# A change to a kernel

A Trainium2 kernel in raw Bass. Each change is traced through the code before it is run; then its result is given, and at the end why.

## The inputs

From the reference program:

~~~python
kernel_name = 'mk_conv_attn_hybrid_d2_conv_nchw128_r2_0a0b21'
~~~

The reference program's inputs, by name, type and shape:

~~~text
x: float32 [8, 64, 32, 32]
L0_conv_w_off1: float32 [18, 64, 3, 3]
L0_conv_b_off1: float32 [18]
L0_conv_w_dc1: float32 [64, 64, 3, 3]
L0_conv_g1: float32 [64]
L0_conv_beta1: float32 [64]
L0_conv_m1: float32 [64]
L0_conv_v1: float32 [64]
L0_conv_w_off2: float32 [18, 64, 3, 3]
L0_conv_b_off2: float32 [18]
L0_conv_w_dc2: float32 [64, 64, 3, 3]
L0_conv_g2: float32 [64]
L0_conv_beta2: float32 [64]
L0_conv_m2: float32 [64]
L0_conv_v2: float32 [64]
L1_attn_Wq: float32 [512, 64]
L1_attn_Wk: float32 [512, 64]
L1_attn_Wv: float32 [512, 64]
L1_attn_Wu: float32 [64, 512]
L1_attn_bu: float32 [64]
L1_ffn_gate_w: float32 [32, 64]
L1_ffn_gate_b: float32 [32]
L1_ffn_weight1: float32 [32, 65, 256]
L1_ffn_weight2: float32 [32, 257, 64]
~~~

## The kernel

This version passes the check below. Parts that the changes do not touch are left out, as marked.

~~~python
import concourse.bass as bass
from concourse import mybir
from contextlib import ExitStack
import numpy as np
F32 = mybir.dt.float32
F16 = mybir.dt.float16
BF16 = mybir.dt.bfloat16
I32 = mybir.dt.int32
U16 = mybir.dt.uint16
ALU = mybir.AluOpType
ACT = mybir.ActivationFunctionType
AX = mybir.AxisListType
NIMG, C, H, W = 8, 64, 32, 32
PAIRS = NIMG // 2
P = 128
PIX = H * W
TAPS = 9
NOFF = 2 * TAPS
PADR, PADC = 1, 1
HP, WP = H + 2 * PADR, W + 2 * PADC
BANK = 512
EPS_BN = 1e-5
REACH = 2
HALVES, HALF_ROWS = 2, H // 2
TILE_ROWS, TILE_COLS = 4, 8
# ... lines 26 to 37 left out
        self.tile_row, self.first, self.n = tile_row, first, n
def near_strips(h, ky):
    out = []
    for tile_row in range(TR):
        first = max(TILE_ROWS * tile_row - 2 * ky, HALF_ROWS * h)
# ... lines 43 to 47 left out
        strip.bank = 0 if room[0] >= strip.n else 1
        strip.at = HALF_ROWS * (strip.bank + 1) - room[strip.bank]
# ... lines 50 to 54 left out
def near_columns(c, kx):
    first = max(TILE_COLS * c - 2 * kx, 0)
# ... lines 57 to 97 left out
NEAR = Near()
# ... lines 99 to 101 left out
def weighted_pe(nc, pe, m, cv, count, tile_row, part, ky):
    if count >= RING:
        pe.wait_ge(cv.emptied, count - RING + 2)
    for col in (2 * part, 2 * part + 1):
        for j in range(4):
            for g in range(2):
                image = IMAGES[g][j]
                rows = slice(C * (image % 2), C * (image % 2) + C)
# ... lines 110 to 114 left out
def columns_pe(nc, pe, m, cv, count, h, tap, part, full=None):
    pe.wait_ge(cv.emptied, count - RING + 2)
    kx = tap % 3
    for col in (2 * part, 2 * part + 1) if full is None else (full,):
        first, n, skip = near_columns(col, kx) if full is None else (0, W, 0)
        for g in range(2):
            rows = group_rows(g, 1)
# ... lines 122 to 131 left out
def rows_pe(nc, pe, m, cv, count, tap, strips):
    pe.wait_ge(cv.emptied, count - RING + 2)
    ky = tap // 3
    for strip in strips:
        for g in range(2):
            rows = group_rows(g, 0)
# ... lines 138 to 144 left out
def clear_out(nc, pe, m, cv, h):
    for bank in range(PAIRS):
        if h:
            pe.wait_ge(cv.finished, bank + 1)
        nc.tensor.matmul(m.ps[:, bank, :], m.zeros[:, 0:P], m.zeros[:, :], start=True, stop=True,
                         skip_group_check=True)
def sampler_pe(nc, pe, m, cv):
# ... lines 152 to 166 left out
    def sample(s, strip, part):
# ... lines 168 to 171 left out
        for col in (2 * part, 2 * part + 1):
            first, width, skip = near_columns(col, kx)
# ... lines 174 to 190 left out
    for s in range(len(STEPS)):
        halves = [(strip, part) for strip in NEAR.strips[s // 3] for part in range(2)]
# ... lines 193 to 205 left out
def sampler_act(nc, act, m, cv):
    def pair(count, item):
        kind, s = item[0:2]
        for g in range(2):
            act.wait_ge(cv.filled, count + g + 1)
            bank = ring_bank(m, count + g)
            if kind == "w":
# ... lines 213 to 215 left out
                nc.scalar.copy(dst.rearrange("p a n -> p (a n)"), bank[:, 0:384]).then_inc(cv.emptied, 1)
# ... lines 217 to 237 left out
def sampler_dve(nc, dve, m, cv):
# ... lines 239 to 248 left out
    def weights(s, strip, g):
# ... lines 250 to 261 left out
        nc.vector.tensor_tensor(dst, hy, hx[:, :, r0:r0 + strip.n, :], ALU.mult).then_inc(cv.s_ready, 1)
# ... lines 263 to 277 left out
        self.tile_row, self.first, self.n, self.at = tile_row, HALF_ROWS * h, HALF_ROWS, 0
# ... lines 279 to 308 left out
def all_act(nc, act, m, cv):
    count, n = FIRST_ITEMS, 0
    for h in range(HALVES):
        for tap in range(TAPS):
# ... lines 313 to 323 left out
            for col in range(TC):
                if n:
                    act.wait_ge(cv.s_ready, 2 * n)
                for g in range(2):
                    act.wait_ge(cv.filled, count + 1)
                    nc.scalar.activation(m.hx[:, 0, g, 0:BANK], ring_bank(m, count), ACT.Abs).then_inc(cv.emptied, 1)
# ... lines 330 to 367 left out
def offsets_pe(nc, pe, m, cv):
    if cv.k:
        pe.wait_ge(m.convs[0].finished, 2 * PAIRS)
        for bank in range(4):
            nc.tensor.matmul(m.ps[:, bank, :], m.zeros[:, 0:P], m.zeros[:, :], start=True, stop=True,
                             skip_group_check=True)
# ... lines 374 to 376 left out
    for half in range(HALVES):
        for t in range(TAPS):
            r0 = PADR - 1 + t // 3 + half * HALF_ROWS
            for j in range(4):
                for g in range(2):
                    image = IMAGES[g][j]
                    rows = slice(C * (image % 2), C * (image % 2) + C)
# ... lines 384 to 395 left out
def offsets_act(nc, act, m, cv):
    for bank in range(4):
# ... lines 398 to 403 left out
    for kind, f, slot, part in NEAR.first_pairs:
        for g in range(2):
            act.wait_ge(cv.filled, count + 1)
            dst = m.y[:, g, slot, 2 * part:2 * part + 2, :]
            nc.scalar.copy(dst.rearrange("p a n -> p (a n)"), ring_bank(m, count)[:, 0:384]).then_inc(cv.emptied, 1)
            count += 1
def offsets_dve(nc, dve, m, cv):
    for bank in range(4):
        o = m.off32[:, bank, :]
        dve.wait_ge(cv.off_ready, 2 * bank + 1)
        nc.vector.tensor_reduce(m.abs_max[:, bank:bank + 1], o, AX.X, ALU.max, apply_absolute_value=True
                                ).then_inc(cv.max_ready, 1)
        if bank == 3:
            dve.wait_ge(cv.max_ready, 4)
            nc.vector.tensor_reduce(m.abs_max[:, 4:5], m.abs_max[:, 0:4], AX.X, ALU.max).then_inc(cv.max_ready, 1)
        dve.wait_ge(cv.off_ready, 2 * bank + 2)
        dve.wait_ge(cv.max_ready, bank + 1)
# ... lines 421 to 455 left out
HEADS, WINDOW, TQ = 8, 32, 32
HG = 2
H4 = HEADS // HG
KEYS = TQ + WINDOW
TILES = P // TQ
BLOCKS = PIX // P
EPS_LN = 1e-5
STATS = 2 * PIX // P
MASK_SCALE, MASKED = 32768.0, -65504.0
# ... lines 465 to 470 left out
def norm_pe(nc, pe, m, ln, beside):
    for pr in range(PAIRS):
        if ("turn", pr) in beside:
            beside["turn", pr]()
        pe.wait_ge(ln.tokens_ready, ln.tokens_before + pr + 1)
        if pr >= 2:
            pe.wait_ge(ln.centred, pr - 1)
        for b in range(PIX // P):
            last = nc.tensor.transpose(m.ps[:, 4 * (pr % 2) + b // 4, b % 4 * P:(b % 4 + 1) * P],
                                       m.tokens[:, pr, b * P:(b + 1) * P], m.identity[:, :])
        last.then_inc(ln.turned, 1)
    for pr in range(PAIRS):
        if ("back", pr) in beside:
            beside["back", pr]()
        pe.wait_ge(ln.scaled, pr + 1)
        if pr >= 2:
            pe.wait_ge(ln.normed, pr - 1)
        for b in range(PIX // P):
            last = nc.tensor.transpose(m.ps[:, 4 * (pr % 2) + 2 + b // 4, b % 4 * P:(b % 4 + 1) * P],
                                       ln.xt[pr][:, b, :], m.identity[:, :])
        last.then_inc(ln.back_in_psum, 1)
def norm_act(nc, act, m, ln, beside):
# ... lines 493 to 499 left out
    for stage in range(PAIRS + 1):
# ... lines 501 to 503 left out
        if pr < PAIRS:
            act.wait_ge(ln.squares_summed, pr + 1)
            nc.scalar.activation(ln.rstd[:, pr, :], ln.squares[:, pr, :], ACT.Sqrt, bias=m.eps_ln[:, 0:1],
                                 scale=1.0 / C).then_inc(ln.std_ready, 1)
# ... lines 508 to 514 left out
def norm_dve(nc, dve, m, ln):
# ... lines 516 to 529 left out
    def variance(pr):
        dve.wait_ge(ln.squared, pr + 1)
        nc.vector.tensor_reduce(ln.squares[:, pr, :].rearrange("p (b a) -> p b a", a=2),
                                ln.square[:, pr % 2, :, :].rearrange("p b (a c) -> p b a c", a=2), AX.X, ALU.add
# ... lines 534 to 545 left out
def norm_pool(nc, pool, m, ln):
    for pr in range(PAIRS):
        pool.wait_ge(ln.rstd_ready, pr + 1)
# ... lines 549 to 755 stand in the diff
CHUNKS = PIX // P
MH = HID // P
# ... lines 758 to 761 left out
def experts_pe(nc, pe, m, ex):
    def logits(group):
        pe.wait_ge(ex.ln.normed, 2 * group + 2)
        pe.wait_ge(ex.ln.centred, 3 + group)
        for half in range(2):
            for pr in (2 * group, 2 * group + 1):
                last = nc.tensor.matmul(m.ps[2 * EXPERTS * (pr % 2):2 * EXPERTS * (pr % 2 + 1), 4 * group + half, :],
                                        m.w_gate[:, :], ex.ln.xh[pr][:, half * BANK:(half + 1) * BANK],
                                        start=True, stop=True)
        last.then_inc(ex.logits_in_psum, 1)
    norm_pe(nc, pe, m, ex.ln, {("back", PAIRS - 1): lambda: logits(0)})
    logits(1)
    for g in range(GROUPS):
        pe.wait_ge(ex.picked, g + 1)
        for q in range(2):
# ... lines 777 to 779 left out
            last.then_inc(ex.pt_in_psum, 1)
    pe.wait_ge(ex.ln.scaled, PAIRS)
    pe.wait_ge(ex.pt_ready, 2 * GROUPS)
# ... lines 783 to 793 left out
        last = nc.tensor.transpose(m.ps[0:C, POOLED_TURNED, g * P:(g + 1) * P], ex.pooled_rows[:, g * C:(g + 1) * C],
                                   m.identity[:, :])
# ... lines 796 to 798 left out
    for e in range(EXPERTS):
        q, k = divmod(e, SIDE)
        last = nc.tensor.matmul(m.ps[ROWS * k:ROWS * (k + 1), HIDDEN_BANKS[q // 2], q % 2 * HID:(q % 2 + 1) * HID],
                                ex.pooled[0:C + 1, e, :], ex.w1[0:C + 1, e, :], start=True, stop=True,
                                skip_group_check=True)
# ... lines 804 to 822 left out
        last = nc.tensor.transpose(m.ps[0:C, ANSWER_TURNED[q // 4], q % 4 * P:(q % 4 + 1) * P],
                                   ex.answer_rows[:, q * C:(q + 1) * C], m.identity[:, :])
# ... lines 825 to 827 left out
        last = nc.tensor.transpose(m.ps[:, ANSWERS, g * C:(g + 1) * C], ex.answer[0:C, g * P:(g + 1) * P],
                                   m.identity[0:C, 0:C])
    last.then_inc(ex.answers_in_psum, 1)
    pe.wait_ge(ex.answer_sb, 1)
    for pr in range(PAIRS):
        if pr >= 2:
            pe.wait_ge(ex.joined, 2 * (pr - 1))
        for half in range(2):
            for image in range(2):
                b = 2 * pr + image
                rows = slice(EXPERTS * (b % PER_GROUP), EXPERTS * (b % PER_GROUP + 1))
# ... lines 839 to 843 left out
def experts_act(nc, act, m, ex):
# ... lines 845 to 849 left out
    def exponentials(g):
        act.wait_ge(ex.gate_max, g + 1)
        nc.scalar.activation(ex.pick[:, g, :], ex.pick[:, g, :], ACT.Exp, bias=ex.neg_max[:, g:g + 1],
                             accum_out=ex.gate_sum[:, g:g + 1]).then_inc(ex.gate_exp, 1)
# ... lines 854 to 857 left out
    for g in range(GROUPS):
        for q in range(2):
            act.wait_ge(ex.pt_in_psum, 2 * g + q + 1)
            nc.scalar.copy(ex.pt[:, 4 * q:4 * q + 4, g * P:(g + 1) * P],
                           m.ps[:, 4 * g + q, :].rearrange("p (c n) -> p c n", c=4)).then_inc(ex.pt_ready, 1)
    for r in range(0, EXPERTS // (2 * SIDE), 2):
        act.wait_ge(ex.hidden_in_psum, r + 1)
        nc.scalar.copy(ex.hidden_rows[:, r, :], m.ps[:, HIDDEN_BANKS[r], :]).then_inc(ex.hidden_copied[0], 1)
# ... lines 866 to 869 left out
def experts_dve(nc, dve, m, ex):
# ... lines 871 to 906 left out
    nc.vector.tensor_tensor(ex.answers[:, :, :], m.ps[:, ANSWERS, 0:GROUPS * C].rearrange("p (g c) -> p g c", g=GROUPS),
                            ex.w2_bias.unsqueeze(1).to_broadcast([P, GROUPS, C]), ALU.add).then_inc(ex.answer_sb, 1)
    for pr in range(PAIRS):
        for half in range(2):
            cols = slice(half * BANK, (half + 1) * BANK)
            dve.wait_ge(ex.spread, 2 * pr + half + 1)
            nc.vector.tensor_tensor(m.tokens[:, pr, cols], m.tokens[:, pr, cols],
                                    m.ps[:, 4 + 2 * (pr % 2) + half, :], ALU.add).then_inc(ex.joined, 1)
class Memory:
    pass
def program(nc, a, out):
    ctx = ExitStack()
    with ctx:
        def sb(name, shape, dt=F32):
            return ctx.enter_context(nc.sbuf_tensor(name, shape, dt))
        def sem(name):
            return ctx.enter_context(nc.semaphore(name))
        m = Memory()
        m.ps = ctx.enter_context(nc.psum_tensor("banks", [P, 8, BANK], F32))
        m.sel = sb("sel", [P, 17, P], F16)
        m.identity = sb("identity", [P, P])
# ... lines 928 to 936 left out
        m.s_all = s_buffer[:, 0:ALL_SLOTS * 2 * BANK].rearrange("p (s g n) -> p s g n", s=ALL_SLOTS, g=2)
        m.tokens = sb("tokens", [P, PAIRS, PIX])
# ... lines 939 to 946 left out
        far = sb("far", [1, 6])
        far_flag = sb("far_flag", [1, 2], I32)
        m.b_off = sb("b_off", [P, 2])
        eps_bn = sb("eps_bn", [P, 1])
# ... lines 951 to 956 left out
        off_buffer = sb("off", [P, TAPS * PIX], BF16)
        m.off = off_buffer[:, :].rearrange("p (t n) -> p t n", t=TAPS)
        m.convs = convs
        m.x_loaded = [sem(f"x_loaded{i}") for i in range(PAIRS)]
        m.conv1_loaded, w_off_loaded = sem("conv1_loaded"), sem("w_off_loaded")
# ... lines 962 to 968 stand in the diff
            cv.w_off = sb(f"w_off{k}", [P, TAPS, NOFF])
            cv.w_dc = sb(f"w_dc{k}", [P, TAPS, C])
            cv.off_in_psum = sem(f"c{k}_off_in_psum")
            cv.max_ready = sem(f"c{k}_max_ready")
# ... lines 973 to 979 left out
            cv.scratch = nc.dram_tensor(f"offsets{k}_dram", (HALVES, 2, 3, 4, NOFF, BANK), BF16, kind="Internal").ap()
# ... lines 981 to 988 left out
        def finish0_act(act, h, strips_done):
            act.wait_ge(convs[0].sampled, strips_done)
            for pr in range(PAIRS):
                dst = convs[1].src[:, pr, :].rearrange("p (r c) -> p r c", c=WP)
                nc.scalar.activation(dst[:, PADR + HALF_ROWS * h:PADR + HALF_ROWS * (h + 1), PADC:PADC + W],
                                     m.ps[:, pr, :].rearrange("p (r c) -> p r c", c=W), ACT.Relu,
                                     bias=bn_shift[:, 0:1], scale=bn_inv[:, 0:1]).then_inc(convs[0].finished, 1)
        def finish0_dve(dve, h, strips_done):
            pass
        def finish1_dve(dve, h, strips_done):
            dve.wait_ge(convs[1].sampled, strips_done)
            for pr in range(PAIRS):
                src = convs[0].src[:, pr, :].rearrange("p (r c) -> p r c", c=WP)
                nc.vector.scalar_tensor_tensor(
                    m.tokens[:, pr, BANK * h:BANK * (h + 1)].rearrange("p (r c) -> p r c", c=W),
                    m.ps[:, pr, :].rearrange("p (r c) -> p r c", c=W), bn_inv[:, 1:2],
                    src[:, PADR + HALF_ROWS * h:PADR + HALF_ROWS * (h + 1), PADC:PADC + W],
                    ALU.mult, ALU.add).then_inc(convs[1].finished, 1)
        def finish1_act(act, h, strips_done):
            for pr in range(PAIRS):
                act.wait_ge(convs[1].finished, PAIRS * h + pr + 1)
                tok = m.tokens[:, pr, BANK * h:BANK * (h + 1)]
                nc.scalar.activation(tok, tok, ACT.Relu, bias=bn_shift[:, 1:2]).then_inc(at.ln.tokens_ready, 1)
        convs[0].finish_act, convs[0].finish_dve = finish0_act, finish0_dve
        convs[1].finish_act, convs[1].finish_dve = finish1_act, finish1_dve
        at = Attention()
        hx_all = y_buffer[:, 9216:15360]
        hat_all = hy_buffer[:, 0:3072]
# ... lines 1017 to 1033 stand in the diff
        at.ln.xh = [at.xh[:, pr, WINDOW:WINDOW + PIX] for pr in range(PAIRS)]
        at.ln.xt = [hx_all[:, 2048 + pr * PIX:2048 + (pr + 1) * PIX].rearrange("p (b n) -> p b n", n=P)
                    for pr in range(PAIRS)]
        ex.ln.xh = [src0[:, pr * PIX:(pr + 1) * PIX] for pr in range(PAIRS)]
        ex.xt = src1[:, 0:4096].rearrange("p (c r n) -> p c r n", c=CHUNKS, r=PAIRS)
        ex.ln.xt = [ex.xt[:, :, pr, :] for pr in range(PAIRS)]
        norm_stats = sb("norm_stats", [P, 3, PAIRS, STATS])
        for ln in (at.ln, ex.ln):
            ln.mean, ln.squares, ln.rstd = (norm_stats[:, k, :, :] for k in range(3))
            ln.square = s_all[:, 1024:3072].rearrange("p (s b n) -> p s b n", s=2, n=P)
        for name, ln in (("at", at.ln), ("ex", ex.ln)):
            ln.tokens_ready = sem(name + "_tokens_ready")
            ln.tokens_before = PAIRS if ln is at.ln else 0
# ... lines 1047 to 1057 left out
        at.g_in_psum = sem("at_g_in_psum")
        at.g_ready = sem("at_g_ready")
        at.xw_in_psum = sem("at_xw_in_psum")
        at.xw_ready = sem("at_xw_ready")
        at.scores_in_psum = sem("at_scores_in_psum")
        at.shifted = sem("at_shifted")
        at.probs_ready = sem("at_probs_ready")
        at.pt_in_psum = sem("at_pt_in_psum")
        at.pt_ready = sem("at_pt_ready")
        at.z_in_psum = sem("at_z_in_psum")
        at.z_ready = sem("at_z_ready")
# ... lines 1069 to 1085 stand in the diff
        ex.w2 = [off_buffer[:, :].bitcast(F32)[:, k * EXPERTS * C:(k + 1) * EXPERTS * C].rearrange(
            "p (e c) -> p e c", e=EXPERTS) for k in range(MH)]
        ex.w2_bias = y_all[:, 8576:8640]
        ex.pick = hx_all[:, 0:2048].rearrange("p (g n) -> p g n", g=GROUPS)
        ex.rest = hx_all[:, 2048:4096].rearrange("p (g n) -> p g n", g=GROUPS)
        ex.pt = hx_all[:, 4096:6144].rearrange("p (c n) -> p c n", c=CHUNKS)
        ex.pooled = hat_all[:, 0:1024].rearrange("p (e b) -> p e b", e=EXPERTS)
        ex.pooled_rows = hat_all[:, 1024:1152]
        ex.hidden_rows = src0[:, 0:2048].rearrange("p (r n) -> p r n", r=4)
        ex.hidden = src0[:, 2048:4096].rearrange("p (r a k b) -> p r a k b", r=4, a=2 * MH, k=SIDE)
        ex.answer_rows = hat_all[:, 1152:1664]
        ex.answer = hat_all[:, 1664:1920]
        ex.answers = y_all[:, 8448:8576].rearrange("p (g n) -> p g n", g=GROUPS)
        ex.top = sb("top", [P, GROUPS, 2, TOPK])
        ex.neg_max = sb("neg_max", [P, GROUPS])
        ex.gate_sum = sb("gate_sum", [P, GROUPS])
# ... lines 1102 to 1104 left out
        ex.pt_in_psum = sem("ex_pt_in_psum")
        ex.pt_ready = sem("ex_pt_ready")
# ... lines 1107 to 1125 left out
        ex.pooled_turned = sem("ex_pooled_turned")
        ex.hidden_copied = [sem(f"ex_hidden_copied{i}") for i in range(2)]
        ex.hidden_turned = sem("ex_hidden_turned")
# ... lines 1129 to 1135 stand in the diff
        conv1_loads = [(convs[0].w_dc[:, :, :], a["w_dc1"])]
        for rg in range(4):
            conv1_loads.append((m.sel[32 * rg:32 * rg + ROWS_OFF, :, :], a["sel"][rg]))
# ... lines 1139 to 1146 stand in the diff
        def _(sp):
            sp.dma_start(convs[0].w_off[:, :, :], a["w_off1"]).then_inc(w_off_loaded, 16)
            sp.dma_start(m.b_off[:, :], a["b_off"]).then_inc(w_off_loaded, 16)
# ... lines 1150 to 1167 left out
            for i in range(PAIRS):
                sp.wait_ge(ex.joined, 2 * i + 2)
                sp.dma_start(out[i], m.tokens[:, i, :]).then_inc(out_done, 16)
            sp.wait_ge(out_done, 16 * PAIRS)
        @block.gpsimd
        def _(pool):
# ... lines 1174 to 1177 left out
            nc.gpsimd.memset(places[1][:, :], 0.0).then_inc(prepared, 1)
            tiles_pool(nc, pool, m, convs[0])
# ... lines 1180 to 1190 stand in the diff
            norm_pool(nc, pool, m, ex.ln)
            pool.wait_ge(ex.ln.scaled, PAIRS)
# ... lines 1193 to 1195 left out
        def _(act):
# ... lines 1197 to 1203 left out
            for cv in convs:
# ... lines 1205 to 1207 left out
                with act.If(flag == 0):
                    sampler_act(nc, act, m, cv)
# ... lines 1210 to 1222 stand in the diff
            attention_act(nc, act, m, at)
            experts_act(nc, act, m, ex)
        @block.vector
        def _(dve):
# ... lines 1227 to 1229 left out
            nc.vector.tensor_tensor(bn_inv[:, :], bn[:, :, 0], bn_tmp[:, 2:4], ALU.mult).then_inc(bn_steps, 1)
            dve.wait_ge(bn_steps, 2)
            nc.vector.tensor_tensor(bn_tmp[:, 0:2], bn[:, :, 2], bn_inv[:, :], ALU.mult).then_inc(bn_steps, 1)
# ... lines 1233 to 1235 left out
            for cv in convs:
# ... lines 1237 to 1245 left out
                with dve.If(flag == 0):
                    sampler_dve(nc, dve, m, cv)
# ... lines 1248 to 1256 stand in the diff
            experts_dve(nc, dve, m, ex)
        @block.tensor
        def _(pe):
            pe.wait_ge(prepared, 2)
            for bank in range(8):
                nc.tensor.matmul(m.ps[:, bank, :], m.zeros[:, 0:P], m.zeros[:, :], start=True, stop=True,
                                 skip_group_check=True)
            pe.wait_ge(w_off_loaded, 48)
            for cv in convs:
# ... lines 1266 to 1268 left out
                pe.wait_ge(cv.max_ready, 5)
                nc.tensor.transpose(m.ps[0:1, 0, 0:P], m.abs_max[:, 4:5], m.identity[:, :]).then_inc(cv.max_turned, 1)
# ... lines 1271 to 1277 left out
            def head_products():
                pe.wait_ge(heads_loaded, 16)
                for h in range(HEADS):
# ... lines 1281 to 1285 left out
                for h in range(HEADS):
                    hg, h4 = divmod(h, H4)
                    last = nc.tensor.matmul(m.ps[C * hg:C * hg + C, 7, h4 * C:(h4 + 1) * C],
                                            w_attn[:, 2, h * C:(h + 1) * C], w_attn[:, 3, h * C:(h + 1) * C],
# ... lines 1290 to 1298 stand in the diff
    f32, f16 = np.float32, np.float16
    c = {}
    sel = np.zeros((4, ROWS_OFF, 17, P), f16)
    pixel = np.arange(P) % 32
    for axis in range(2):
        at = [pixel // TILE_COLS, pixel % TILE_COLS][axis]
        for version in range(17):
            for row in range(ROW_COORD):
                sel[axis::2, row, version] = np.arange(P) // 32 == row % 4
# ... lines 1308 to 1310 left out
    places = np.ones((4, 2, TAPS, H, W), f32)
    places[0::2, 0] = np.arange(H)[:, None]
# ... lines 1313 to 1320 stand in the diff
def layout(v):
    d = {}
    x = np.pad(v["x"], ((0, 0), (0, 0), (PADR, PADR), (PADC, PADC)))
    d["x"] = x.reshape(PAIRS, P, HP * WP).transpose(1, 0, 2)
    for k in (1, 2):
        w = v[f"L0_conv_w_off{k}"].reshape(TAPS, 2, C, TAPS).transpose(2, 3, 1, 0).reshape(C, TAPS, NOFF)
        d[f"w_off{k}"] = np.concatenate([w, w])
        w = v[f"L0_conv_w_dc{k}"].transpose(1, 2, 3, 0).reshape(C, TAPS, C)
        d[f"w_dc{k}"] = np.concatenate([w, w])
    d["b_off"] = np.zeros((P, 2), v["L0_conv_b_off1"].dtype)
# ... lines 1331 to 1333 left out
    d["bn"] = np.stack([np.stack([np.tile(v[f"L0_conv_{n}{k}"], 2) for n in ("g", "beta", "m", "v")], 1)
                        for k in (1, 2)], 1)
    per_head = [v[f"L1_attn_W{n}"].reshape(HEADS, C, C).transpose(1, 0, 2) for n in "qkv"]
    per_head.append(v["L1_attn_Wu"].T.reshape(HEADS, C, C).transpose(1, 0, 2))
    d["w_attn"] = np.stack(per_head, 1).reshape(C, 4, HEADS * C)
    d["bu"] = np.tile(v["L1_attn_bu"], 2)[:, None]
# ... lines 1340 to 1366 left out
~~~

## The check

Each version is built for the chip and then run in the instruction-level simulator with its race detector on. The run must end, and the outputs must be finite and agree with the reference within bounds. A version can fail by a data race, a semaphore race, a deadlock, NaN or inf, wrong values, a read of memory that it has not written, or a refusal by the build. The simulator fills memory that was never written with NaN and refuses most reads of bytes that still belong to an earlier tile.

## Change 1, to the kernel above

~~~diff
--- before.py
+++ after.py
@@ -549,207 +549,262 @@
         x = ln.xt[pr].rearrange("p b (a c) -> p b a c", a=2)
         nc.gpsimd.tensor_tensor(x, x, ln.rstd[:, pr, :].rearrange("p (b a) -> p b a", a=2).unsqueeze(3).to_broadcast(
             [P, PIX // P, 2, C]), ALU.mult).then_inc(ln.scaled, 1)
-TURN_AHEAD, SCORES_AHEAD, QUERIES_AHEAD = 1, 2, 3
+TURN_AHEAD, KEYS_AHEAD, SCORES_AHEAD, QUERIES_AHEAD = 1, 2, 3, 4
 ALL_BLOCKS = PAIRS * BLOCKS
+BODY = 4
+TURNS = ALL_BLOCKS // BODY
+SPAN = WINDOW + P
+SLOTS_P = 4
+def exists(i, b):
+    return not isinstance(i, int) or i * BODY + b < ALL_BLOCKS
 def attention_pe(nc, pe, m, at):
-    def queries(i, b, hg):
+    def queries(i, b, carry=None):
+        pe.wait_ge(at.windows_ready, i * BODY + b + 1)
         if b:
-            pe.wait_ge(at.g_ready, (i * BLOCKS + b - 1) * 2 + hg + 1)
-        first = WINDOW + b % BLOCKS * P
+            pe.wait_ge(at.g_ready, (i * BODY + b) * 2)
         for h in range(H4):
-            last = nc.tensor.matmul(m.ps[:, hg, h * P:(h + 1) * P], at.a_heads[:, hg * H4 + h, :],
-                                    at.xh[:, bass.ds(i + b // BLOCKS, 1), first:first + P], start=True, stop=True)
-        last.then_inc(at.g_in_psum, 1)
-    def scores(i, b):
-        pe.wait_ge(at.g_ready, (i * BLOCKS + b) * 2 + 2)
-        pe.wait_ge(at.pair_windows_ready, i * BLOCKS + b + 1)
+            for image in range(2):
+                rows = slice(C * image, C * image + C)
+                if carry is not None and (h, image) == (H4 - 1, 1):
+                    carry()
+                last = nc.tensor.matmul(m.ps[:, image, h * P:(h + 1) * P], at.a_heads[rows, h, :],
+                                        at.window[rows, b % 4, WINDOW:SPAN], start=True, stop=True)
+                if h == H4 - 1:
+                    last.then_inc(at.g_in_psum, 1)
+    def scores(i, b, carry=None):
+        pe.wait_ge(at.g_ready, (i * BODY + b) * 2 + 2)
+        pe.wait_ge(at.swapped_ready, (i * BODY + b) * 2 + 2)
         if b:
-            pe.wait_ge(at.shifted, i * BLOCKS + b)
-        for bank in range(2):
-            nc.tensor.matmul(m.ps[:, 2 + bank, :], m.identity16[:, :], m.mask[:, :], start=True, stop=False,
+            pe.wait_ge(at.shifted, i * BODY + b)
+        for hg in range(HG):
+            rows = slice(TQ * hg, TQ * hg + TQ)
+            nc.tensor.matmul(m.ps[:, 2 + hg, :], m.spread_q[rows, :], m.mask[rows, :], start=True, stop=False,
                              skip_group_check=True)
-        for j in range(TILES):
-            for hg in range(HG):
-                bank, first = divmod((j * HG + hg) * 2 * KEYS, BANK)
-                last = nc.tensor.matmul(m.ps[:, 2 + bank, first:first + 2 * KEYS], at.g[:, b % 2, hg, j, :],
-                                        at.pair_windows[:, b % 2, j, :, :], start=False, stop=True,
-                                        skip_group_check=True)
+        for image in range(2):
+            for j in range(TILES):
+                first = (image * TILES + j % 2 * 2 + j // 2) * KEYS
+                for hg in range(HG):
+                    rows = slice(C * hg, C * hg + C)
+                    keys = at.window if image == hg else at.swapped
+                    if carry is not None and (image, j, hg) == (1, TILES - 1, HG - 1):
+                        carry()
+                    last = nc.tensor.matmul(m.ps[:, 2 + hg, first:first + KEYS], at.g[rows, b % 2, image, j, :],
+                                            keys[rows, b % 4, j * TQ:j * TQ + KEYS], start=False, stop=True,
+                                            skip_group_check=True)
         last.then_inc(at.scores_in_psum, 1)
     def turn_keys(i, b):
         if b:
-            pe.wait_ge(at.xw_ready, (i * BLOCKS + b) * 2)
-        pe.wait_ge(at.windows_ready, i * BLOCKS + b + 1)
-        for j in range(TILES):
-            last = nc.tensor.transpose(m.ps[:, 5, j * P:(j + 1) * P], at.windows[:, b % 4, j, :], m.identity[:, :])
+            pe.wait_ge(at.xw_ready, i * BODY + b)
+        pe.wait_ge(at.windows_ready, i * BODY + b + 1)
+        if b >= KEYS_AHEAD:
+            pe.wait_ge(at.added, i * BODY + b)
+        for odd in range(2):
+            last = nc.tensor.transpose(m.ps[:, 7, (2 + odd) * P:(3 + odd) * P],
+                                       at.window[:, b % 4, odd * TQ:odd * TQ + P], m.identity[:, :])
         last.then_inc(at.xw_in_psum, 1)
     def turn_probs(i, b, image):
         if image == 0:
-            pe.wait_ge(at.probs_ready, i * BLOCKS + b + 1)
+            pe.wait_ge(at.probs_ready, i * BODY + b + 1)
         if b or image:
-            pe.wait_ge(at.pt_ready, (i * BLOCKS + b) * 2 + image)
-        for j in range(TILES):
-            last = nc.tensor.transpose(m.ps[:, 4, j * P:(j + 1) * P], at.p[:, b % 2, image, j * P:(j + 1) * P],
-                                       m.identity[:, :])
+            pe.wait_ge(at.pt_ready, (i * BODY + b) * 2 + image)
+        for odd in range(2):
+            for hg in range(HG):
+                k = odd * HG + hg
+                last = nc.tensor.transpose(m.ps[:, 4, k * P:(k + 1) * P], at.p[:, b % SLOTS_P, hg, image, odd, :],
+                                           m.identity[:, :])
         last.then_inc(at.pt_in_psum, 1)
-    def values(i, b, image):
-        pe.wait_ge(at.pt_ready, (i * BLOCKS + b) * 2 + image + 1)
+    def before_values(i, b, image):
+        pe.wait_ge(at.pt_ready, (i * BODY + b) * 2 + image + 1)
         if image == 0:
-            pe.wait_ge(at.xw_ready, (i * BLOCKS + b) * 2 + 2)
-        pe.wait_ge(at.z_ready, (i * BLOCKS + b) * 2 + image + 1)
-        for j in range(TILES):
-            last = nc.tensor.matmul(m.ps[:, 6, j * P:(j + 1) * P], at.xw[:, b % 2, image, j, :],
-                                    at.pt[:, image, j * P:(j + 1) * P], start=True, stop=True)
+            pe.wait_ge(at.xw_ready, i * BODY + b + 1)
+        pe.wait_ge(at.z_ready, (i * BODY + b) * 2 + image + 1)
+    def values(b, image):
+        for odd in range(2):
+            first = (image * 2 + odd) * P
+            for hg in range(HG):
+                k = odd * HG + hg
+                for late in range(2):
+                    rows = slice(KEYS * late, KEYS * late + KEYS)
+                    last = nc.tensor.matmul(m.ps[C * hg:C * hg + C, 5 + late, first:first + P],
+                                            at.xw[rows, b % 2, odd, C * image:C * image + C],
+                                            at.pt[rows, image, k * P:(k + 1) * P], start=True, stop=True,
+                                            skip_group_check=True)
         last.then_inc(at.z_in_psum, 1)
     def project_values(i, b):
-        pe.wait_ge(at.z_ready, (i * BLOCKS + b) * 2 + 3)
-        pe.wait_ge(at.added, i * BLOCKS + b + 1)
+        pe.wait_ge(at.z_ready, (i * BODY + b) * 2 + 3)
+        if not exists(i, b + KEYS_AHEAD):
+            pe.wait_ge(at.added, i * BODY + b + 2)
+            pe.wait_ge(at.xw_ready, ALL_BLOCKS)
         z = at.z[:, :, :].rearrange("p a (j h q) -> p a h j q", j=TILES, h=H4)
         for h in range(H4):
             for image in range(2):
-                last = nc.tensor.matmul(m.ps[C * image:C * image + C, 7, (b % 2) * P:(b % 2 + 1) * P],
+                last = nc.tensor.matmul(m.ps[C * image:C * image + C, 7, 0:P],
                                         at.b_heads[:, h, :], z[:, image, h, :, :], start=(h == 0), stop=(h == H4 - 1),
                                         skip_group_check=True)
         last.then_inc(at.projected, 1)
-    for hg in range(HG):
-        queries(0, 0, hg)
+    def body(i):
+        for b in range(BODY):
+            if exists(i, b + QUERIES_AHEAD):
+                queries(i, b + QUERIES_AHEAD, lambda: before_values(i, b, 0))
+            else:
+                before_values(i, b, 0)
+            values(b, 0)
+            if exists(i, b + TURN_AHEAD):
+                turn_probs(i, b + TURN_AHEAD, 0)
+            if exists(i, b + SCORES_AHEAD):
+                scores(i, b + SCORES_AHEAD, lambda: before_values(i, b, 1))
+            else:
+                before_values(i, b, 1)
+            values(b, 1)
+            if exists(i, b + TURN_AHEAD):
+                turn_probs(i, b + TURN_AHEAD, 1)
+            if exists(i, b + KEYS_AHEAD):
+                turn_keys(i, b + KEYS_AHEAD)
+            project_values(i, b)
+    queries(0, 0)
+    turn_keys(0, 0)
+    queries(0, 1)
     scores(0, 0)
-    turn_keys(0, 0)
-    for hg in range(HG):
-        queries(0, 1, hg)
+    turn_keys(0, 1)
+    queries(0, 2)
     scores(0, 1)
-    for hg in range(HG):
-        queries(0, 2, hg)
+    queries(0, 3)
+    scores(0, 2)
     for image in range(2):
         turn_probs(0, 0, image)
-    with pe.Fori(0, PAIRS) as i:
-        for b in range(BLOCKS):
-            scores(i, b + SCORES_AHEAD)
-            values(i, b, 0)
-            turn_probs(i, b + TURN_AHEAD, 0)
-            queries(i, b + QUERIES_AHEAD, 0)
-            values(i, b, 1)
-            turn_probs(i, b + TURN_AHEAD, 1)
-            queries(i, b + QUERIES_AHEAD, 1)
-            turn_keys(i, b + TURN_AHEAD)
-            project_values(i, b)
-    pe.wait_ge(at.g_ready, (ALL_BLOCKS + QUERIES_AHEAD) * 2)
-    pe.wait_ge(at.shifted, ALL_BLOCKS + SCORES_AHEAD)
-    pe.wait_ge(at.pt_ready, (ALL_BLOCKS + TURN_AHEAD) * 2)
-    pe.wait_ge(at.xw_ready, (ALL_BLOCKS + TURN_AHEAD) * 2)
+    with pe.Fori(0, TURNS - 1) as i:
+        body(i)
+    body(TURNS - 1)
 def attention_act(nc, act, m, at):
-    def queries(i, b, hg):
+    def queries(i, b):
         if b >= 2:
-            act.wait_ge(at.scores_in_psum, i * BLOCKS + b - 1)
-        act.wait_ge(at.g_in_psum, (i * BLOCKS + b) * 2 + hg + 1)
-        nc.scalar.copy(at.g[:, b % 2, hg, :, :].rearrange("p j (h q) -> p h j q", h=H4),
-                       m.ps[:, hg, :].rearrange("p (h j q) -> p h j q", h=H4, j=TILES)).then_inc(at.g_ready, 1)
+            act.wait_ge(at.scores_in_psum, i * BODY + b - 1)
+        for image in range(2):
+            act.wait_ge(at.g_in_psum, (i * BODY + b) * 2 + image + 1)
+            nc.scalar.copy(at.g[:, b % 2, image, :, :].rearrange("p j (h q) -> p h j q", h=H4),
+                           m.ps[:, image, :].rearrange("p (h j q) -> p h j q", h=H4, j=TILES)).then_inc(at.g_ready, 1)
     def exponentials(i, b):
-        act.wait_ge(at.shifted, i * BLOCKS + b + 1)
-        nc.scalar.activation(at.p[:, b % 2, :, :], at.p[:, b % 2, :, :], ACT.Exp).then_inc(at.exp_ready, 1)
+        act.wait_ge(at.shifted, i * BODY + b + 1)
+        p = at.p[:, b % SLOTS_P, :, :, :, :].rearrange("p h a o n -> p (h a o n)")
+        nc.scalar.activation(p, p, ACT.Exp).then_inc(at.exp_ready, 1)
     def probs(i, b, image):
         if b:
-            act.wait_ge(at.z_in_psum, (i * BLOCKS + b - 1) * 2 + image + 1)
-        act.wait_ge(at.pt_in_psum, (i * BLOCKS + b) * 2 + image + 1)
+            act.wait_ge(at.z_in_psum, (i * BODY + b - 1) * 2 + image + 1)
+        act.wait_ge(at.pt_in_psum, (i * BODY + b) * 2 + image + 1)
         nc.scalar.copy(at.pt[:, image, :], m.ps[:, 4, :]).then_inc(at.pt_ready, 1)
     def values(i, b, image):
         if image == 0:
-            act.wait_ge(at.projected, i * BLOCKS + b + 1)
-        act.wait_ge(at.z_in_psum, (i * BLOCKS + b) * 2 + image + 1)
-        nc.scalar.copy(at.z[:, image, :], m.ps[:, 6, :]).then_inc(at.z_ready, 1)
-    for hg in range(HG):
-        queries(0, 0, hg)
-    for hg in range(HG):
-        queries(0, 1, hg)
+            act.wait_ge(at.projected, i * BODY + b + 1)
+        act.wait_ge(at.z_in_psum, (i * BODY + b) * 2 + image + 1)
+        nc.scalar.copy(at.z[:, image, :].rearrange("p (a n) -> p a n", a=2),
+                       m.ps[:, 5:7, image * 2 * P:(image + 1) * 2 * P]).then_inc(at.z_ready, 1)
+    def body(i):
+        for b in range(BODY):
+            if exists(i, b + QUERIES_AHEAD):
+                queries(i, b + QUERIES_AHEAD)
+            values(i, b, 0)
+            if exists(i, b + TURN_AHEAD):
+                probs(i, b + TURN_AHEAD, 0)
+            values(i, b, 1)
+            if exists(i, b + TURN_AHEAD):
+                probs(i, b + TURN_AHEAD, 1)
+            if exists(i, b + SCORES_AHEAD):
+                exponentials(i, b + SCORES_AHEAD)
+    queries(0, 0)
+    queries(0, 1)
+    queries(0, 2)
     exponentials(0, 0)
+    queries(0, 3)
     exponentials(0, 1)
-    for hg in range(HG):
-        queries(0, 2, hg)
+    exponentials(0, 2)
     for image in range(2):
         probs(0, 0, image)
-    with act.Fori(0, PAIRS) as i:
-        for b in range(BLOCKS):
-            values(i, b, 0)
-            probs(i, b + TURN_AHEAD, 0)
-            exponentials(i, b + SCORES_AHEAD)
-            queries(i, b + QUERIES_AHEAD, 0)
-            values(i, b, 1)
-            probs(i, b + TURN_AHEAD, 1)
-            queries(i, b + QUERIES_AHEAD, 1)
+    with act.Fori(0, TURNS - 1) as i:
+        body(i)
+    body(TURNS - 1)
 def attention_dve(nc, dve, m, at):
-    bank = m.ps[:, 2:4, :].rearrange("p a n -> p (a n)").rearrange("p (g a k) -> p a g k", a=2, k=KEYS)
+    bank = m.ps[:, 2:4, :].rearrange("p a (g k) -> p a g k", k=KEYS)
     def block(b):
-        return at.p[:, b % 2, :, :].rearrange("p a (g k) -> p a g k", k=KEYS)
+        return at.p[:, b % SLOTS_P, :, :, :, :].rearrange("p h a o (l k) -> p h (a o l) k", k=KEYS)
     def less_max(i, b):
-        st = at.stats[:, b % 2, :, :, :]
-        dve.wait_ge(at.scores_in_psum, i * BLOCKS + b + 1)
-        if b >= 2:
-            dve.wait_ge(at.pt_in_psum, (i * BLOCKS + b - 1) * 2)
+        st = at.stats[:, b % SLOTS_P, :, :, :]
+        dve.wait_ge(at.scores_in_psum, i * BODY + b + 1)
         nc.vector.tensor_reduce(st[:, 0, :, :], bank, AX.X, ALU.max).then_inc(at.max_ready, 1)
-        dve.wait_ge(at.max_ready, i * BLOCKS + b + 1)
+        dve.wait_ge(at.max_ready, i * BODY + b + 1)
         nc.vector.tensor_tensor(block(b), bank, st[:, 0, :, :].unsqueeze(3).to_broadcast([P, 2, TILES * HG, KEYS]),
                                 ALU.subtract).then_inc(at.shifted, 1)
     def sums(i, b):
-        st = at.stats[:, b % 2, :, :, :]
-        dve.wait_ge(at.exp_ready, i * BLOCKS + b + 1)
+        st = at.stats[:, b % SLOTS_P, :, :, :]
+        dve.wait_ge(at.exp_ready, i * BODY + b + 1)
         nc.vector.tensor_reduce(st[:, 1, :, :], block(b), AX.X, ALU.add).then_inc(at.sum_ready, 1)
-        dve.wait_ge(at.sum_ready, i * BLOCKS + b + 1)
+        dve.wait_ge(at.sum_ready, i * BODY + b + 1)
         nc.vector.reciprocal(st[:, 2, :, :], st[:, 1, :, :]).then_inc(at.rsum_ready, 1)
     def keys(i, b):
-        dve.wait_ge(at.xw_in_psum, i * BLOCKS + b + 1)
-        if b:
-            dve.wait_ge(at.projected, i * BLOCKS + b)
-        for hg in range(HG):
-            rows = slice(KEYS * hg, KEYS * hg + KEYS)
-            nc.vector.tensor_copy(at.xw[rows, b % 2, :, :, hg * C:(hg + 1) * C].rearrange("p a j c -> p j a c"),
-                                  m.ps[rows, 5, :].rearrange("p (j a c) -> p j a c", j=TILES, a=2)
-                                  ).then_inc(at.xw_ready, 1)
+        dve.wait_ge(at.xw_in_psum, i * BODY + b + 1)
+        if b >= KEYS_AHEAD:
+            dve.wait_ge(at.projected, i * BODY + b)
+        nc.vector.tensor_copy(at.xw[:, b % 2, :, :].rearrange("p o n -> p (o n)"), m.ps[:, 7, 2 * P:4 * P]
+                              ).then_inc(at.xw_ready, 1)
     def join(i, b):
-        dve.wait_ge(at.projected, i * BLOCKS + b + 2)
-        tok = m.tokens[:, bass.ds(i, 1), b * P:(b + 1) * P].rearrange("p a n -> p (a n)")
-        nc.vector.scalar_tensor_tensor(tok, m.ps[:, 7, (b % 2) * P:(b % 2 + 1) * P], m.bu[:, 0:1], tok,
-                                       ALU.add, ALU.add).then_inc(at.added, 1)
+        dve.wait_ge(at.projected, i * BODY + b + 2)
+        halves = m.tokens[:, :, :].rearrange("p a (h n) -> p (a h) n", n=BODY * P)
+        if isinstance(i, int):
+            tok = halves[:, i, b * P:(b + 1) * P]
+        else:
+            tok = halves[:, bass.ds(i, 1), b * P:(b + 1) * P].rearrange("p a n -> p (a n)")
+        nc.vector.scalar_tensor_tensor(tok, m.ps[:, 7, 0:P], m.bu[:, 0:1], tok, ALU.add, ALU.add).then_inc(at.added, 1)
+    def body(i):
+        for b in range(BODY):
+            if exists(i, b + SCORES_AHEAD):
+                less_max(i, b + SCORES_AHEAD)
+            if exists(i, b + KEYS_AHEAD):
+                keys(i, b + KEYS_AHEAD)
+            join(i, b)
+            if exists(i, b + SCORES_AHEAD):
+                sums(i, b + SCORES_AHEAD)
     nc.vector.tensor_copy(at.mark[:, 0:1], m.bu[:, 0:1]).then_inc(at.z_ready, 1)
     nc.vector.tensor_copy(at.mark[:, 1:2], m.bu[:, 0:1]).then_inc(at.projected, 1)
     nc.vector.tensor_copy(at.mark[:, 2:3], m.bu[:, 0:1]).then_inc(at.added, 2)
     keys(0, 0)
     less_max(0, 0)
+    keys(0, 1)
     less_max(0, 1)
     sums(0, 0)
+    less_max(0, 2)
     sums(0, 1)
-    with dve.Fori(0, PAIRS) as i:
-        for b in range(BLOCKS):
-            less_max(i, b + SCORES_AHEAD)
-            sums(i, b + SCORES_AHEAD)
-            keys(i, b + TURN_AHEAD)
-            join(i, b)
+    sums(0, 2)
+    with dve.Fori(0, TURNS - 1) as i:
+        body(i)
+    body(TURNS - 1)
 def attention_pool(nc, pool, m, at):
     def windows(b):
         if b >= 4:
             pool.wait_ge(at.xw_in_psum, b - 3)
-        if b % BLOCKS == 0 and b < ALL_BLOCKS:
+        if b % BLOCKS == 0:
             pool.wait_ge(at.ln.normed, b // BLOCKS + 1)
-        first = at.xh[:, b // BLOCKS, b % BLOCKS * P:b % BLOCKS * P + KEYS]
-        nc.gpsimd.tensor_copy(at.windows[:, b % 4, :, :].rearrange("p j (a k) -> p j a k", a=2),
-                              bass.AP(first.tensor, first.offset, [first.ap[0], [TQ, TILES], [0, 2], [1, KEYS]])
-                              ).then_inc(at.windows_ready, 1)
-        if b >= 2:
-            pool.wait_ge(at.scores_in_psum, b - 1)
-        nc.gpsimd.tensor_tensor(at.pair_windows[:, b % 2, :, :, :],
-                                bass.AP(first.tensor, first.offset, [first.ap[0], [TQ, TILES], [0, 2], [1, KEYS]]),
-                                m.image_of[:, :].unsqueeze(1).unsqueeze(3).to_broadcast([P, TILES, 2, KEYS]),
-                                ALU.mult).then_inc(at.pair_windows_ready, 1)
+        cols = slice(b % BLOCKS * P, b % BLOCKS * P + SPAN)
+        nc.gpsimd.tensor_copy(at.window[:, b % 4, :], at.xh[:, b // BLOCKS, cols]).then_inc(at.windows_ready, 1)
+        for image in range(2):
+            there, here = slice(C * (1 - image), C * (1 - image) + C), slice(C * image, C * image + C)
+            if image == 0:
+                pool.wait_ge(at.windows_ready, b + 1)
+            else:
+                pool.wait_ge(at.swapped_ready, 2 * b + 1)
+            nc.gpsimd.tensor_copy(at.swapped[there, b % 4, :], at.xh[here, b // BLOCKS, cols]
+                                  ).then_inc(at.swapped_ready, 1)
+        pool.wait_ge(at.swapped_ready, 2 * b + 2)
     def probs(b):
-        p = at.p[:, b % 2, :, :].rearrange("p a (g k) -> p (a g) k", k=KEYS)
+        p = at.p[:, b % SLOTS_P, :, :, :, :].rearrange("p h a o (l k) -> p (h a o l) k", k=KEYS)
         pool.wait_ge(at.rsum_ready, b + 1)
-        scale = at.stats[:, b % 2, 2, :, :].rearrange("p a g -> p (a g)")
+        scale = at.stats[:, b % SLOTS_P, 2, :, :].rearrange("p a g -> p (a g)")
         nc.gpsimd.tensor_tensor(p, p, scale.unsqueeze(2).to_broadcast([P, 2 * TILES * HG, KEYS]),
                                 ALU.mult).then_inc(at.probs_ready, 1)
-    for b in range(QUERIES_AHEAD):
+    for b in range(4):
         windows(b)
-    for b in range(ALL_BLOCKS + TURN_AHEAD):
+    for b in range(ALL_BLOCKS):
         probs(b)
-        if b + QUERIES_AHEAD < ALL_BLOCKS + SCORES_AHEAD:
-            windows(b + QUERIES_AHEAD)
+        if b + 4 < ALL_BLOCKS:
+            windows(b + 4)
 EXPERTS, TOPK, HID = 32, 8, 256
 GROUPS = NIMG * EXPERTS // P
 PER_GROUP = NIMG // GROUPS
@@ -962,7 +1017,7 @@
         for k in range(2):
             cv = Conv()
             cv.k = k
-            spare = k * ((PAIRS + 1) * (WINDOW + PIX) - PAIRS * HP * WP)
+            spare = 0
             place = sb(f"src{k}", [P, PAIRS * HP * WP + spare])
             places.append(place)
             cv.src = place[:, 0:PAIRS * HP * WP].rearrange("p (i n) -> p i n", i=PAIRS)
@@ -1017,17 +1072,17 @@
         s_all = s_buffer[:, 0:3072]
         y_all = y_buffer[:, 0:9216]
         src0, src1 = places
-        at.xh = src1[:, :].rearrange("p (i n) -> p i n", i=PAIRS + 1)
-        at.windows = src0[:, 0:2048].rearrange("p (s j n) -> p s j n", s=4, j=TILES)
-        at.pair_windows = src0[:, 2048:3072].rearrange("p (s j a k) -> p s j a k", s=2, j=TILES, a=2)
-        at.g = hx_all[:, 0:2048].rearrange("p (s g j n) -> p s g j n", s=2, g=HG, j=TILES)
-        at.p = hx_all[:, 2048:4096].rearrange("p (s a n) -> p s a n", s=2, a=2)
-        at.pt = hx_all[:, 4096:5120].rearrange("p (a n) -> p a n", a=2)
-        at.xw = hat_all[:, 0:2048].rearrange("p (s a j n) -> p s a j n", s=2, a=2, j=TILES)
+        at.xh = src1[:, 0:PAIRS * (WINDOW + PIX)].rearrange("p (i n) -> p i n", i=PAIRS)
+        at.window = src0[:, 0:4 * SPAN].rearrange("p (s n) -> p s n", s=4)
+        at.swapped = src0[:, 4 * SPAN:8 * SPAN].rearrange("p (s n) -> p s n", s=4)
+        at.g = hx_all[:, 0:2048].rearrange("p (s a j n) -> p s a j n", s=2, a=2, j=TILES)
+        at.p = hx_all[:, 2048:6144].rearrange("p (s h a o n) -> p s h a o n", s=SLOTS_P, h=HG, a=2, o=2)
+        at.pt = hat_all[:, 0:1024].rearrange("p (a n) -> p a n", a=2)
+        at.xw = hat_all[:, 1024:1536].rearrange("p (s o n) -> p s o n", s=2, o=2)
         at.z = hat_all[:, 2048:3072].rearrange("p (a n) -> p a n", a=2)
-        at.a_heads = s_all[:, 0:1024].rearrange("p (h n) -> p h n", h=HEADS)
+        at.a_heads = s_all[:, 0:512].rearrange("p (h n) -> p h n", h=H4)
         at.b_heads = y_all[:, 8192:8448].rearrange("p (h n) -> p h n", h=H4)
-        at.stats = sb("stats", [P, 2, 3, 2, TILES * HG])
+        at.stats = sb("stats", [P, SLOTS_P, 3, 2, TILES * HG])
         at.mark = sb("mark", [P, 3])
         at.ln, ex = LayerNorm(), Experts()
         ex.ln = LayerNorm()
@@ -1069,17 +1124,16 @@
         at.projected = sem("at_projected")
         at.added = sem("at_added")
         at.windows_ready = sem("at_windows_ready")
-        at.pair_windows_ready = sem("at_pair_windows_ready")
+        at.swapped_ready = sem("at_swapped_ready")
         at.exp_ready = sem("at_exp_ready")
         at.max_ready = sem("at_max_ready")
         at.sum_ready = sem("at_sum_ready")
         at.rsum_ready = sem("at_rsum_ready")
         w_attn = y_all[0:C, 0:4 * HEADS * C].rearrange("p (k n) -> p k n", k=4)
-        m.identity16 = sb("identity16", [P, P], F16)
+        m.spread_q = sb("spread_q", [P, P], F16)
         m.mask = sb("mask", [P, BANK], F16)
         m.eps_ln = sb("eps_ln", [P, 1])
         m.bu = sb("bu", [P, 1])
-        m.image_of = sb("image_of", [P, 2])
         m.w_gate = sb("w_gate", [P, 2 * EXPERTS])
         m.b_gate = sb("b_gate", [P, 1])
         ex.w1 = y_all[:, 0:8192].rearrange("p (e n) -> p e n", e=EXPERTS)
@@ -1129,7 +1183,6 @@
         ex.answer_copied = sem("ex_answer_copied")
         ex.answers_in_psum = sem("ex_answers_in_psum")
         heads_loaded = sem("heads_loaded")
-        heads_cleared = sem("heads_cleared")
         heads_in_psum, heads_ready, cleared = sem("heads_in_psum"), sem("heads_ready"), sem("cleared")
         out_done = sem("out_done")
         block = ctx.enter_context(nc.Block())
@@ -1139,8 +1192,7 @@
             conv1_loads.append((off_buffer.bitcast(U16)[32 * rg + ROW_COORD:32 * rg + ROW_ONE + 1, :], a["places"][rg]))
         loads = [(m.identity[:, :], a["identity"]),
                  (convs[1].w_off[:, :, :], a["w_off2"]), (convs[1].w_dc[:, :, :], a["w_dc2"]),
-                 (m.identity16[:, :], a["identity16"]), (m.mask[:, :], a["mask"]), (m.bu[:, :], a["bu"]),
-                 (m.image_of[:, :], a["image_of"]),
+                 (m.spread_q[:, :], a["spread_q"]), (m.mask[:, :], a["mask"]), (m.bu[:, :], a["bu"]),
                  (m.w_gate[:, :], a["w_gate"]), (m.b_gate[:, :], a["b_gate"])]
         NLOAD = 16 * len(loads)
         @block.sync
@@ -1180,11 +1232,9 @@
             pool.wait_ge(convs[0].finished, 2 * PAIRS)
             tiles_pool(nc, pool, m, convs[1])
             pool.wait_ge(convs[1].finished, 2 * PAIRS)
-            nc.gpsimd.memset(hat_all[:, 0:2048], 0.0).then_inc(cleared, 1)
             for i in range(PAIRS):
                 nc.gpsimd.memset(at.xh[:, i, 0:WINDOW], 0.0).then_inc(cleared, 1)
-            nc.gpsimd.memset(at.xh[:, PAIRS, :], 0.0).then_inc(cleared, 1)
-            pool.wait_ge(cleared, 2 + PAIRS)
+            pool.wait_ge(cleared, PAIRS)
             norm_pool(nc, pool, m, at.ln)
             attention_pool(nc, pool, m, at)
             pool.wait_ge(at.added, 2 + ALL_BLOCKS)
@@ -1210,13 +1260,10 @@
                 with act.Else():
                     all_act(nc, act, m, cv)
             def head_products():
-                act.wait_ge(heads_cleared, 1)
                 act.wait_ge(heads_in_psum, 2)
-                for image in range(2):
-                    rows = slice(C * image, C * image + C)
-                    nc.scalar.activation(at.a_heads[rows, :, rows],
-                                         m.ps[rows, 6, :].rearrange("p (h n) -> p h n", h=HEADS),
-                                         ACT.Copy, scale=1.0 / 8.0).then_inc(heads_ready, 1)
+                nc.scalar.activation(at.a_heads[:, :, :].rearrange("p h (g n) -> p g h n", g=HG),
+                                     m.ps[:, 6, :].rearrange("p (g h n) -> p g h n", g=HG, h=H4),
+                                     ACT.Copy, scale=1.0 / 8.0).then_inc(heads_ready, 1)
                 nc.scalar.copy(at.b_heads[:, :, :], m.ps[:, 7, 0:H4 * C].rearrange("p (h n) -> p h n", h=H4)
                                ).then_inc(heads_ready, 1)
             norm_act(nc, act, m, at.ln, {0: head_products})
@@ -1248,9 +1295,7 @@
                 with dve.Else():
                     all_dve(nc, dve, m, cv)
             dve.wait_ge(convs[1].finished, 2 * PAIRS)
-            nc.vector.memset(at.a_heads, 0.0).then_inc(heads_cleared, 1)
             norm_dve(nc, dve, m, at.ln)
-            dve.wait_ge(cleared, 1)
             attention_dve(nc, dve, m, at)
             dve.wait_ge(at.added, 2 + ALL_BLOCKS)
             nc.vector.tensor_copy(at.mark[:, 0:1], m.bu[:, 0:1]).then_inc(ex.ln.tokens_ready, PAIRS)
@@ -1290,9 +1335,8 @@
                                             start=True, stop=True)
                 last.then_inc(heads_in_psum, 1)
             pe.wait_ge(convs[1].finished, 2 * PAIRS)
-            norm_pe(nc, pe, m, at.ln, {("turn", 2): head_products, ("back", 0): lambda: pe.wait_ge(heads_ready, 3)})
+            norm_pe(nc, pe, m, at.ln, {("turn", 2): head_products, ("back", 0): lambda: pe.wait_ge(heads_ready, 2)})
             pe.wait_ge(at.ln.normed, PAIRS)
-            pe.wait_ge(cleared, 2 + PAIRS)
             attention_pe(nc, pe, m, at)
             experts_pe(nc, pe, m, ex)
 def constants():
@@ -1313,8 +1357,7 @@
     places[1::2, 0] = np.arange(W)[None, :]
     c["places"] = (places.reshape(4, 2, TAPS * PIX).view(np.uint32) >> 16).astype(np.uint16)
     c["identity"] = np.eye(P, dtype=f32)
-    c["image_of"] = np.kron(np.eye(2), np.ones((C, 1))).astype(f32)
-    c["identity16"] = (np.eye(P) * MASK_SCALE).astype(f16)
+    c["spread_q"] = np.tile(np.eye(TQ) * MASK_SCALE, (P // TQ, P // TQ)).astype(f16)
     qq, kk = (np.arange(P) % TQ)[:, None], np.arange(KEYS)[None, :]
     c["mask"] = np.tile(np.where((kk > qq) & (kk <= qq + WINDOW), 0.0, MASKED), (1, TILES * HG)).astype(f16)
     return c
~~~

### Trace

1. The diff, hunk by hunk.
 - Attention constants: `BODY = 4`, `TURNS = 8`, `SPAN = 160`, `SLOTS_P = 4`, look-aheads 1, 2, 3, 4, and `exists`.
 - PE: queries use banks 0/1, scores 2/3, probability transposes 4, values 5/6, projection and key transposes 7. Some waits move into `carry`.
 - ACT and DVE: seven-trip loops plus an integer tail, and `xw_ready` now counts one per block; Pool: new `window` and `swapped`.
 - Layout: `spare = 0`; `at.p` has four slots; `pt` moves into `hat_all`, where `xw` shrinks; `a_heads` shrinks.
 - Constants: `spread_q` replaces `identity16`; `image_of` goes. `heads_cleared` and its memset go, `cleared` drops to `PAIRS`, and `heads_ready` is awaited at 2.

2. Extents. `at.xh` needs 4·1056 = 4224 columns and `src1` has 4·34·34 = 4624. `window` and `swapped` take `src0` 0:640 and 640:1280. `p` takes 4·1024 columns, exactly `hx_all[:, 2048:6144]`. In `hat_all`, pt has 0:1024, xw 1024:1536, z 2048:3072. The last window slice starts at 7·128 and ends at 1056. `stats` grows by 384 bytes per partition while `src1` loses 2624. All fit.

3. Does the head product fill `a_heads` without the memset? The single activation writes `"p h (g n) -> p g h n"`, all 512 columns on 128 partitions. ACT then increments `heads_ready` twice, matching `pe.wait_ge(heads_ready, 2)`. `ln.square` starts at s_all column 1024, so it is disjoint. Complete.

4. Values in queries and scores. `a_heads[rows, h, :]` is [64,128], giving output partitions (hg, c). Scores take `at.g[rows...]` for hg. For image 0, hg 1, keys are `swapped[64:128]`, written by `swapped[there]` from `xh[0:64]`; image 1, hg 0 mirrors it. The mask product is K = 32 with tiled identities, giving 32768·mask[m % 32], the earlier value. Its `start=True` covers all 512 columns, so later `start=False` products add.

5. Values in the second half. Column group `image*4 + j%2*2 + j//2` is (a, o, l) with j = o + 2l, as in `p h (a o l) k`. The transposed window at odd·32 puts tile j's keys on partitions 64l to 64l+63, the `late` rows. The z copy places late at 256 and odd at 128 columns, so column j·128 is right for `"p a (j h q)"`. The join's `(a h)` half i and block b is global block 4i+b. Consistent.

6. Bank 7 is the suspicious sharing: can PE write it while DVE reads? `added` starts at 2. At iteration b, `turn_keys(b+2)` waits `xw_ready >= b+2` (keys 0..b+1 copied) and `added >= b+2` (joins 0..b-1 done). `project_values(b)` follows on PE without waiting for keys(b+2). But `keys(b+2)` waits `projected >= b+2`, and with the initial 1 that means projection b is complete. Join(b) needs the same. The next PE write, `turn_keys(b+3)`, needs keys(b+2) and join(b). At the tail, project(30) waits `added >= 32` and `xw_ready >= 32`; project(31) waits `added >= 33`. No overlap. Projection starts clear bits but not data, so the transposed keys survive.

7. Other PSUM banks. Queries(b) wait `g_ready >= 2b`; image 0 may be copied from bank 0 while PE finishes bank 1. Scores(b) wait `shifted >= b`. Turn_probs wait the previous `pt_ready`. Values for image 1 wait `z_ready >= 2b+2`, which with the initial 1 means image 0 was copied from banks 5 and 6. Closed.

8. Row tiles sharing a bank. Queries send rows 0:64 to bank 0 and 64:128 to bank 1; values send late 0 to bank 5, late 1 to bank 6. In scores, mask hg 1 uses rows 32:64 into bank 3, and later rows 64:128 write bank 3. The product between them uses rows 0:64, which includes 32:64, so it follows the mask product in the same array rows. The Trainium skill (TensorE) states that matmuls start and complete in program order, so the bank 3 product starts after that one. How the two tile sizes interact is not stated exactly, which leaves a small residue.

9. Slot reuse of `p`. `less_max(b+3)` reuses block b-1's slot and lost its `pt_in_psum` wait. It waits `scores_in_psum >= b+4`; PE issues scores(b+3) in iteration b, after turn_probs(b-1) of iteration b-2. Matmul-class completions are ordered, so old probabilities have been read. The same edge covers `stats`, since those transposes waited for Pool's product. Closed.

10. Slot reuse of `window`. Pool's windows(4) waits `xw_in_psum >= 1`, yet the prologue issues turn_keys(0) before scores(0). Can slot 0 be overwritten early? windows(4) follows probs(0), which waits `rsum_ready >= 1`; that needs sums(0), exp, shifted and therefore scores(0). In general windows(b+4) follows probs(b), which follows scores(b). It closes, through probs rather than the direct wait.

11. Slot reuse of the rest. ACT's g(b) waits scores(b-2). pt(b+1) waits `z_in_psum` of block b and the same image. xw(b+2) waits projection b, after values(b,1). z(b,0) waits projection b-1. All closed.

12. Deadlock, prologue. PE runs queries 0, keys 0, queries 1, scores 0, keys 1, queries 2, scores 1, queries 3, scores 2, then turn_probs. ACT's queries(2) needs scores 0 and queries(3) needs scores 1, both earlier on PE. DVE's sums(0) needs ACT's exponentials(0), whose predecessors need only scores 0. Pool fills four windows without PE waits. It advances.

13. Deadlock, middle trip. In queries(b+4), the carry needs pt(b,0), xw(b) and z through b-1, all from earlier iterations. The scores(b+3) carry needs z(b,0); ACT reaches it after queries(b+4), already issued by PE. turn_probs(b+1) needs sums(b+1) of DVE iteration b-2. DVE's keys(b+2) waits project(b), which of ACT's work needs only what is placed before exponentials(b+3). No cycle. The loop's last trip, i = 6, reaches block 24+3+4 = 31; body(7) guards the rest, and Pool makes exactly 32 products.

14. Semaphores fed by two engines. `z_ready >= 1` and `projected >= 1` can first be met only by DVE's marks: ACT's first z needs `projected >= 1`, and PE's first projection needs `z_ready >= 3`. `added` has DVE alone. No alternative increment meets a wait.

15. Pool order and legality. The swap copies move between starts 0 and 64. They read only `xh`, whose data is guarded by `ln.normed` and whose pads by `cleared >= PAIRS`. Each swap increments `swapped_ready`, and scores wait for both. No Pool operand is in PSUM. A Pool instruction reading another core's output would need a semaphore wait by the Trainium skill (GPSIMD); these waits exist.

16. Handover. Experts start after `added >= 34`, which follows join 31, projection 31 and every window, probability and z read. The surplus-block waits leave with the surplus blocks. The SP load lines and the code that collects constants are left out and cannot be judged.

17. Weighing. No printed line yields a fault. The riskiest access is `project_values` and `turn_keys` sharing bank 7 with DVE, closed by `dve.wait_ge(at.projected, i * BODY + b)` together with the `added` and `xw_ready` waits. The residue is the row-tile mix in scores and the hidden lines. The forecast is that the version passes.

Verdict before the run: it passes the check (chance of passing: 82 in 100).

### Result

The version passed the check. It also gave the right result on a Trainium2 chip.

## Why change 1 passed

A near version failed with a data race:

~~~text
RaceCondition: Serialization hazard (Pool instruction with Q7 core 4 writing SBUF partitions 64-79 then Pool instruction with Q7 core 0 writing SBUF partitions 64-79): the earlier instruction is Pool instruction #83 and engine Pool is only synchronized with Pool instructions through #80 when the current instruction issues; two Q7 cores both reading, or both writing, the same 16 SBUF partitions at the same time can corrupt data and hang the Pool engine (seen on trn2 hardware). Make the Pool engine wait for the earlier instruction's completion before it issues the current one.
Earlier instruction:
[cut]
~~~

From that version to this one:

~~~diff
--- before.py
+++ after.py
@@ -787,6 +787,11 @@
         for image in range(2):
             there, here = slice(C * (1 - image), C * (1 - image) + C), slice(C * image, C * image + C)
+            if image == 0:
+                pool.wait_ge(at.windows_ready, b + 1)
+            else:
+                pool.wait_ge(at.swapped_ready, 2 * b + 1)
             nc.gpsimd.tensor_copy(at.swapped[there, b % 4, :], at.xh[here, b // BLOCKS, cols]
                                   ).then_inc(at.swapped_ready, 1)
+        pool.wait_ge(at.swapped_ready, 2 * b + 2)
     def probs(b):
         p = at.p[:, b % SLOTS_P, :, :, :, :].rearrange("p h a o (l k) -> p (h a o l) k", k=KEYS)
~~~

The place that could most easily break is Pool's cross-half copy in `windows(b)`: `nc.gpsimd.tensor_copy(at.swapped[there, b % 4, :], at.xh[here, b // BLOCKS, cols])` reads one half of the partitions and writes the other. The message has core 0 writing partitions 64-79, which fits cores counted from the operand's start partition: core 0 writes them when `there` starts at 64, while in a full-width Pool instruction core 4 writes them. Two Pool instructions back to back then put two cores on the same 16 partitions.

The first and the last of the three added waits keep them apart. `pool.wait_ge(at.windows_ready, b + 1)` holds the first swap until the full-width window copy is complete. `pool.wait_ge(at.swapped_ready, 2 * b + 1)` orders the two swaps, which by the message's rule do not meet: one reads partitions 0-63 and writes 64-127, the other the reverse, so no partition is read by both or written by both. `pool.wait_ge(at.swapped_ready, 2 * b + 2)` holds the next full-width Pool instruction until both swaps are done.

The near version lacks all three. Its message names core 4 writing 64-79, then core 0 writing 64-79, with Pool synchronized only through #80 while the earlier one is #83. The later one is the image 0 swap, the only printed Pool write that starts at partition 64, and the first wait stands right before it. The message as printed does not say which full-width instruction #83 is; the window copy just before the swap is one candidate. The deciding rule comes from the message. The GPSIMD page supplies that consecutive Pool instructions are no barrier between cores.

The trace in hindsight. The forecast was right. Step 15 decided it, but only partly: it credits the added waits with ordering a Pool instruction that reads another core's output. The swaps read `xh`, not `window`; what `windows_ready` guards is two cores on the same 16 partitions, a hazard the step never states. It also does not mention `2 * b + 2`, which protects the following full-width instruction. Step 17 names bank 7 as the riskiest access and so passes over this one.

Step 8 rested on a guess about row tiles of two sizes sharing bank 3; the simulator pass and the correct chip run found no fault there, though they state no general rule. Step 16 names the left-out lines as unjudged. Step 12 is false in one clause: what stands before `exponentials(0, 0)` on ACT needs more than scores 0, since ACT's `queries(0, 2)` also waits `g_in_psum` for PE's queries 2, which PE issues after keys 1. The prologue still advances, because keys 1 needs only DVE's `keys(0, 0)` and Pool's window copy.

To carry over. When a change adds Pool copies whose operands start at another partition than their neighbours' operands, check that a completion wait stands before each such copy and after the last, even where no data passes between them.
